# A change to a kernel

A Trainium2 kernel in raw Bass. Each change is traced through the code before it is run; then its result is given, and at the end why.

## The inputs

From the reference program:

~~~python
kernel_name = 'mk_gps_d2_gnn_r8_1b6e70'
~~~

The reference program's inputs, by name, type and shape:

~~~text
x: float32 [2500, 256]
src: int32 [42500]
dst: int32 [42500]
edge_type_8: int32 [42500]
L0_gnn_basis: float32 [4, 256, 256]
L0_gnn_comp: float32 [8, 4]
L0_gnn_loop_weight: float32 [256, 256]
L0_gnn_bias_param: float32 [256]
L0_mix_Wqkv: float32 [768, 256]
L0_mix_bqkv: float32 [768]
L0_mix_Wproj: float32 [256, 256]
L0_mix_bproj: float32 [256]
L0_mix_temperature: float32 [1, 8, 1, 1]
L0_ffn_gate_w: float32 [256, 8]
L0_ffn_gate_b: float32 [8]
L0_ffn_W1: float32 [8, 256, 512]
L0_ffn_b1: float32 [8, 512]
L0_ffn_W2: float32 [8, 512, 256]
L0_ffn_b2: float32 [8, 256]
L1_gnn_W: float32 [8, 256, 64]
L1_gnn_a: float32 [8, 128]
L1_gnn_Wo: float32 [512, 256]
L1_gnn_bo: float32 [256]
L1_mix_Wq: float32 [256, 256]
L1_mix_Wkv: float32 [512, 256]
L1_mix_Wproj: float32 [256, 256]
L1_mix_bproj: float32 [256]
L1_ffn_Wr: float32 [256, 8]
L1_ffn_br: float32 [8]
L1_ffn_W1: float32 [8, 256, 256]
L1_ffn_b1: float32 [8, 256]
L1_ffn_g1: float32 [8, 256]
L1_ffn_be1: float32 [8, 256]
L1_ffn_m1: float32 [8, 256]
L1_ffn_v1: float32 [8, 256]
L1_ffn_W2: float32 [8, 256, 256]
L1_ffn_b2: float32 [8, 256]
L1_ffn_g2: float32 [8, 256]
L1_ffn_be2: float32 [8, 256]
L1_ffn_m2: float32 [8, 256]
L1_ffn_v2: float32 [8, 256]
L1_ffn_Wo: float32 [8, 256, 256]
L1_ffn_bo: float32 [8, 256]
~~~

## The kernel

This version passes the check below. Parts that the changes do not touch are left out, as marked.

~~~python
from contextlib import ExitStack, contextmanager
import concourse.bass as bass
from concourse import mybir
F32 = mybir.dt.float32
F16 = mybir.dt.float16
I32 = mybir.dt.int32
ALU = mybir.AluOpType
ACT = mybir.ActivationFunctionType
AX = mybir.AxisListType.X
ds = bass.ds
P = 128
N = 2500
T = -(-N // P)
NP = T * P
LAST = N - (T - 1) * P
D = 256
K = D // P
E = 42500
EP, EC = 125, 340
assert EP * EC == E
R = 8
NB = 4
CB = EC // T
CW = CB + CB % 2
H = 8
DH = D // H
SUP = 2
UN = 6
NSUP = (E + T * (SUP * P - 1)) // (SUP * P)
NSUP = -(-NSUP // UN) * UN
NSLOT = NSUP * SUP
LN_EPS = 1e-5
# ... lines 33 to 35 left out
GT = 4
NG = T // GT
class Link:
    def __init__(self, eng, sem):
        self.eng, self.sem, self.base, self.k = eng, sem, 0, 0
    def inc(self, ins):
        ins.then_inc(self.sem, 1)
        self.k += 1
    def __call__(self, ins):
        self.inc(ins)
        self.eng.wait_ge(self.sem, self.base + self.k)
# ... lines 47 to 53 left out
        self.base, self.k = start + n * per, 0
def hold(eng, sem, value, held):
    eng.wait_ge(sem, value)
    eng.sem_inc(held, 1)
class Store:
    pass
def tensors(nc, ctx):
    def sb(name, shape, dt=F32):
        return ctx.enter_context(nc.sbuf_tensor(name, shape, dt))
    def ps(name, shape, dt=F32):
        return ctx.enter_context(nc.psum_tensor(name, shape, dt))
    sems = []
    def sem(name):
        sems.append(nc.alloc_semaphore(name))
        return sems[-1]
    @ctx.callback
    def _():
        nc.clear_and_free_semaphores(sems)
        nc.all_engine_barrier()
    return sb, ps, sem
def layernorm_stats(dve, link, st, stats, mean, var, taken=False):
    if not taken:
        with link.loop(T, 1) as t:
            link.inc(dve.bn_stats(stats[:, ds(t * 6, 6)], st.x[:, ds(t * D, D)]))
        dve.wait_ge(link.sem, link.base + link.k)
    s = stats[:, :].rearrange("p (t c) -> p t c", c=6)
    link.inc(dve.tensor_tensor(mean[:, :], s[:, :, 1], s[:, :, 4], ALU.add))
    link.inc(dve.tensor_tensor(s[:, :, 0], s[:, :, 1], s[:, :, 4], ALU.subtract))
    link(dve.tensor_tensor(var[:, :], s[:, :, 2], s[:, :, 5], ALU.add))
    link.inc(dve.tensor_scalar(mean[:, :], mean[:, :], 0.5, None, ALU.mult))
    link.inc(dve.tensor_scalar(var[:, :], var[:, :], 1.0 / D, LN_EPS, ALU.mult, ALU.add))
# ... lines 85 to 91 stand in the diff
        dst_i = sb("dst_i", [EP, EC], I32)
        src_i = sb("src_i", [EP, EC], I32)
# ... lines 94 to 114 stand in the diff
        rstd = sb("rstd", [P, T])
        xn = sb("xn", [P, 3, D])
        xT = sb("xT", [P, XR, D])
        loop_p = sb("loop_p", [P, 2, D])
        basis = sb("basis", [P, NB, K, D])
        comp = sb("comp", [P, R * NB])
# ... lines 121 to 135 stand in the diff
        rstd_ready = sem("rstd_ready")
        centered = sem("centered")
        xn_ready = sem("xn_ready")
# ... lines 139 to 141 left out
        lv_ready = sem("lv_ready")
        qk_ready = sem("qk_ready")
# ... lines 144 to 183 stand in the diff
                if XR <= t < 2 * XR:
                    sp.wait_ge(xT_stored[t - XR], 16)
                    sp.dma_start(st.xT_f[:, t - XR], st.xT_table[(t - XR) * P:(t - XR + 1) * P, :]).then_inc(st.xT_in[t - XR], 16)
            for r in range(XR):
                sp.wait_ge(xT_stored[r], 16 * (T // XR))
            sp.wait_ge(basis_in, 16 * (NB + 2))
# ... lines 190 to 242 stand in the diff
            link.inc(dve.tensor_scalar(src_i[:, :], e_i[:, :], 11, None, ALU.logical_shift_right))
# ... lines 244 to 300 stand in the diff
                    act.wait_ge(lv_ready, t - XR + 1)
                    act.wait_ge(qk_ready, t - XR + 1)
# ... lines 303 to 317 stand in the diff
            act.wait_ge(v1_made, 1)
            for t in range(T):
# ... lines 320 to 328 left out
                nc.scalar.copy(v1_t[:, :, t * (DH + 1):t * (DH + 1) + DH], p_lv[:, t % 2, D:].rearrange("p (h e) -> p h e", h=H))
                nc.scalar.copy(loop_p[:, t % 2], p_lv[:, t % 2, 0:D]).then_inc(lv_used, 1)
                act.wait_ge(qk_ready, t + 1)
# ... lines 332 to 338 stand in the diff
                    pe.wait_ge(xT_ready, t - 1)
# ... lines 340 to 354 stand in the diff
                for out, w, used, ready in ((p_lv, w_lv, lv_used, lv_ready), (p_qk, w_qk, qk_used, qk_ready)):
                    if t >= 2:
# ... lines 357 to 360 left out
def front0(nc, io, st):
    with ExitStack() as ctx:
        sb, ps, sem = tensors(nc, ctx)
# ... lines 364 to 377 left out
        dv = sem("dv1")
# ... lines 379 to 383 left out
        h_copied = sem("h_copied")
        h_stored = [sem(f"h_stored{u}") for u in range(2)]
# ... lines 386 to 391 stand in the diff
        @block.sync
        def _(sp):
            def load(t):
                sp.wait_ge(h_ready, 4 * (t - XR + 1))
                sp.dma_start(xT[:, t % XR], st.xT_table[t * P:(t + 1) * P, :]).then_inc(xT_in[t % XR], 16)
            for t in range(T):
                sp.wait_ge(h_copied, 4 * (t + 1))
                sp.dma_start(st.h_table[t * P:(t + 1) * P, :], h_out[:, t % 2]).then_inc(h_stored[t % 2], 16)
                if t + XR < T:
# ... lines 401 to 406 stand in the diff
            dve.memset(zero[:, :], 0.0).then_inc(zeroed, 1)
            def hots(g, u):
                if g >= 2:
                    dve.wait_ge(hot_used, g - 1)
                wide = [EP, P, CW]
# ... lines 412 to 418 left out
            def squares(t):
                part = qk_t[:, :, t * DH:(t + 1) * DH]
                link(dve.tensor_tensor(sq_t, part, part, ALU.mult))
                link(dve.tensor_reduce(st.nrm[:, :].rearrange("p (g t) -> p g t", g=2 * H)[:, :, t:t + 1], sq_t, AX, ALU.add))
            for t in range(T):
                hots(t, t % 2)
# ... lines 425 to 430 stand in the diff
            scale = float(DH) ** 0.25
# ... lines 432 to 453 left out
        def _(act):
            for t in range(T):
                if t >= 2:
                    act.wait_ge(h_stored[t % 2], 16 * (t // 2))
                for q in range(4):
                    act.wait_ge(h_ready, 4 * t + q + 1)
                    nc.scalar.copy(h_out[:, t % 2, q * 512:(q + 1) * 512], p_h[:, q]).then_inc(h_copied, 1)
            act.wait_ge(ss_ready, 1)
            nc.scalar.activation(st.nrm[:, :], st.nrm[:, :], ACT.Sqrt).then_inc(nrm_ready, 1)
# ... lines 463 to 497 left out
def mix0_and_gather(nc, io, st):
    RING = 6
    BF16 = mybir.dt.bfloat16
    with ExitStack() as ctx:
        sb, ps, sem = tensors(nc, ctx)
# ... lines 503 to 525 left out
        dv = sem("dv2")
        consts = sem("consts2")
# ... lines 528 to 552 left out
        block = ctx.enter_context(nc.Block())
# ... lines 554 to 566 left out
        def _(sp):
            sp.dma_start(st.w_p0[:, :, :], io["wproj0"].rearrange("(k p) o -> p k o", p=P)).then_inc(st.w_in0, 16)
            sp.dma_start(st.b_a0[:, :], io["L0_mix_bproj"].partition_broadcast(P)).then_inc(st.w_in0, 16)
            sp.dma_start(st.b_b0[:, :], io["L0_gnn_bias_param"].partition_broadcast(P)).then_inc(st.w_in0, 16)
            sp.dma_start(st.w_g0[:, :, :], io["L0_ffn_gate_w"].rearrange("(k p) o -> p k o", p=P)).then_inc(st.w_g0_in, 16)
            sp.dma_start(st.b_g0[:, :], io["L0_ffn_gate_b"].partition_broadcast(P)).then_inc(st.w_g0_in, 16)
        @block.gpsimd
        def _(pool):
            for s in range(NBATCH):
                r = s % RING
                if s >= RING:
                    pool.wait_ge(agg_done, GR * (s - RING + 1))
                for j in range(BATCH):
                    at = s * BATCH + j
                    pool.indirect_dma_start(rows[:, r, j], None, st.h_rows,
                                            bass.IndirectOffsetOnAxis(ap=st.row_rel[:, at:at + 1], axis=0)).then_inc(gathered[r], 16)
        @block.vector
        def _(dve):
# ... lines 585 to 599 left out
            for k in range(3):
                part = slice(k * DH, (k + 1) * DH)
                for c in range(2):
                    link.inc(dve.tensor_copy(turn_b[part, c * DH:(c + 1) * DH], st.ident[part, part]))
            dve.wait_ge(dv, link.base + link.k)
# ... lines 605 to 612 left out
            dve.sem_inc(consts, 1)
            def one_hot(s):
                dve.tensor_tensor(oh[:, s % RING], st.iota[:, :].unsqueeze(1).broadcast_to([P, BATCH, P]),
                                  st.dloc[:, s * BATCH:(s + 1) * BATCH].unsqueeze(2).broadcast_to([P, BATCH, P]),
                                  ALU.is_equal).then_inc(oh_ready, 1)
# ... lines 618 to 702 left out
            for p in range(PAIRS):
                keys(HG * p)
                if p:
                    s = kv_batch(p, SEAM)
                    tiles = tiles_of(s)
                    divide(BL * p - 1)
                    sums(s, tiles)
                for m in range(HG):
                    s = kv_batch(p, m)
                    tiles = None if s is None else tiles_of(s)
# ... lines 713 to 718 left out
                for g in range(BL):
                    q = BL * p + g
                    for c in range(CH):
                        s = y_batch(p, g, c)
                        tiles = None if s is None else tiles_of(s)
# ... lines 724 to 904 left out
def out0(nc, io, st):
    NO = 4
    with ExitStack() as ctx:
        sb, ps, sem = tensors(nc, ctx)
# ... lines 909 to 911 left out
        p_t = ps("p_t0", [P, 2, 512])
        p_o = ps("p_o0", [P, NO, 512])
        w_in = st.w_in0
        dv = sem("dv3")
# ... lines 916 to 920 left out
        block = ctx.enter_context(nc.Block())
# ... lines 922 to 984 left out
        sb, ps, sem = tensors(nc, ctx)
        mean = sb("mean_m", [P, T])
        sd = sb("sd_m", [P, T])
        rstd = sb("rstd_m", [P, T])
# ... lines 989 to 999 left out
        upper = sb("upper_m", [P, P])
        ones = sb("ones_m", [P, P])
# ... lines 1002 to 1007 left out
        count = sb("count_m", [P, NE])
        blocks_i = sb("blocks_i_m", [P, NE], I32)
        blocks = sb("blocks_m", [P, NE])
        cum = sb("cum_m", [P, NE])
        base = sb("base_m", [P, NE])
# ... lines 1013 to 1016 left out
        hi = sb("hi_m", [P, NCH])
        lo = sb("lo_m", [P, NCH])
# ... lines 1019 to 1023 left out
        after = sb("after_m", [1, NBM, NE])
        owner = sb("owner_m", [1, NBM])
        p_t = ps("p_t_m", [P, 2, 512])
# ... lines 1027 to 1030 left out
        w_in = st.w_g0_in
        dv = sem("dv_m")
        made = sem("made_m")
        consts = sem("consts_m")
        x_kept = sem("x_kept")
        xn_kept = sem("xn_kept")
        var_ready = sem("var_ready_m")
        sd_ready = sem("sd_ready_m")
        xn_ready = sem("xn_ready_m")
# ... lines 1040 to 1045 left out
        counted = sem("counted_m")
        hot_ready = sem("hot_ready_m")
        inverted = sem("inverted_m")
        block = ctx.enter_context(nc.Block())
        NCONST = 8
# ... lines 1051 to 1171 left out
        def _(act):
            act.wait_ge(var_ready, 1)
            nc.scalar.activation(sd[:, :], sd[:, :], ACT.Sqrt).then_inc(sd_ready, 1)
            for q in range(T // 2):
                act.wait_ge(transposed, q + 1)
                if q > 1:
                    act.wait_ge(gated, 2 * (q - 1))
                nc.scalar.copy(xT[:, q % 2], p_t[:, q % 2]).then_inc(xT_ready, 1)
            act.wait_ge(lg_ready, 1)
            nc.scalar.activation(lg[:, :, :], lg[:, :, :], ACT.Exp).then_inc(ex_ready, 1)
# ... lines 1182 to 1219 left out
        sb, ps, sem = tensors(nc, ctx)
# ... lines 1221 to 1228 left out
        p_t = ps("p_tg", [P, 2, 512])
# ... lines 1230 to 1241 left out
        block = ctx.enter_context(nc.Block())
# ... lines 1243 to 1262 left out
        def _(sp):
            sp.wait_ge(scattered, 16 * NBM)
            for g in range(NBLK):
                sp.dma_start(st.x[:, g * BT * D:(g + 1) * BT * D].rearrange("p (t d) -> p t d", d=D),
                             st.x_acc[g * BT * P:(g + 1) * BT * P, :].rearrange("(t p) d -> p t d", p=P)).then_inc(st.x_back[g], 16)
# ... lines 1268 to 1363 left out
        sb, ps, sem = tensors(nc, ctx)
        stats = sb("stats1", [P, T * 6])
        mean = sb("mean1", [P, T])
        sd = sb("sd1", [P, T])
        rstd = sb("rstd1", [P, T])
# ... lines 1369 to 1385 left out
        ones = sb("ones1", [2 * H, P])
# ... lines 1387 to 1391 left out
        p_t = ps("p_t1", [P, 2, 512])
# ... lines 1393 to 1395 left out
        p_c = ps("p_c1", [P, 2, 512])
        w_in = sem("w_in1")
        dv = sem("dv_front1")
        var_ready = sem("var_ready1")
        sd_ready = sem("sd_ready1")
        wa_ready = sem("wa_ready1")
        xn_ready = sem("xn_ready1")
# ... lines 1403 to 1419 left out
        spread = sem("spread1")
# ... lines 1421 to 1427 left out
        block = ctx.enter_context(nc.Block())
# ... lines 1429 to 1449 left out
        def _(pool):
            pool.memset(st.acc[:, :], 0.0).then_inc(acc_cleared, 1)
            pool.wait_ge(acc_cleared, 1)
# ... lines 1453 to 1464 left out
            def norm(t):
                if t >= 2:
                    dve.wait_ge(transposed, t - 1)
                dve.tensor_scalar(xn[:, t % 2], st.x[:, t * D:(t + 1) * D], mean[:, t:t + 1], rstd[:, t:t + 1],
                                  ALU.subtract, ALU.mult).then_inc(xn_ready, 1)
# ... lines 1470 to 1635 left out
        sb, ps, sem = tensors(nc, ctx)
# ... lines 1637 to 1648 left out
        dv = sem("dv_z")
        sum_ready = sem("sum_ready")
        ln_ready = sem("ln_ready")
        block = ctx.enter_context(nc.Block())
# ... lines 1653 to 1699 left out
        def _(act):
            wide = act.value_load(st.wide_flag[0:1, 0:1], min_val=0, max_val=1)
            with act.If(wide > 0):
                act.wait_ge(sum_ready, 1)
                nc.scalar.activation(zsum[:, :], zsum[:, :], ACT.Ln).then_inc(ln_ready, 1)
# ... lines 1705 to 1727 left out
        sb, ps, sem = tensors(nc, ctx)
# ... lines 1729 to 1741 left out
        dv = sem("dv_g")
# ... lines 1743 to 1756 left out
        block = ctx.enter_context(nc.Block())
        @block.gpsimd
        def _(pool):
            for s in range(NBATCH):
                r = s % RING
                if s >= RING:
                    pool.wait_ge(agg_done, GR * (s - RING + 1))
                for j in range(BATCH):
                    at = s * BATCH + j
                    pool.indirect_dma_start(rows[:, r, j], None, st.g_table,
                                            bass.IndirectOffsetOnAxis(ap=st.row_src[:, at:at + 1], axis=0)).then_inc(gathered[r], 16)
        @block.sync
        def _(sp):
            for s in range(NBATCH):
                if s >= NR:
                    sp.wait_ge(ohT_ready, s - NR + 1)
                if s == 8:
                    sp.dma_start(st.w_o1[:, :, :], io["L1_gnn_Wo"].rearrange("(k p) o -> p k o", p=P)).then_inc(st.w_in1, 16)
                    sp.dma_start(st.w_p1[:, :, :], io["wproj1"].rearrange("(k p) o -> p k o", p=P)).then_inc(st.w_in1, 16)
                    sp.dma_start(st.b_o1[:, :], io["L1_gnn_bo"].partition_broadcast(P)).then_inc(st.w_in1, 16)
                    sp.dma_start(st.b_p1[:, :], io["L1_mix_bproj"].partition_broadcast(P)).then_inc(st.w_in1, 16)
                sp.dma_start(where[:, s % NR], st.d_table[s * BATCH:(s + 1) * BATCH, :].partition_broadcast(P)).then_inc(where_in[s % NR], 16)
# ... lines 1779 to 1913 left out
def out1(nc, io, st):
    with ExitStack() as ctx:
        sb, ps, sem = tensors(nc, ctx)
# ... lines 1917 to 1925 left out
        p_t = ps("p_to", [P, 2, 512])
        p_m = ps("p_mo", [P, 2, 512])
        p_s = ps("p_so", [P, 2, 512])
        p_o = ps("p_oo", [P, 2, 512])
        w_in = st.w_in1
        dv = sem("dvo")
# ... lines 1932 to 1946 left out
        block = ctx.enter_context(nc.Block())
        @block.sync
        def _(sp):
            sp.dma_start(st.w_g[:, :, :], io["L1_ffn_Wr"].rearrange("(k p) o -> p k o", p=P)).then_inc(st.par_in, 16)
            sp.dma_start(st.b_g[:, :], io["L1_ffn_br"].partition_broadcast(P)).then_inc(st.par_in, 16)
            sp.dma_start(st.bo[:, :], io["L1_ffn_bo"]).then_inc(st.par_in, 16)
            for n in PARS:
                sp.dma_start(st.par[n][:, :], io["ffn_" + n]).then_inc(st.par_in, 16)
            for e in range(NE):
                for w, name in ((st.f1, "L1_ffn_W1"), (st.f2, "L1_ffn_W2"), (st.f3, "L1_ffn_Wo")):
                    sp.dma_start(w[:, e], io[name][e].rearrange("(k p) o -> p k o", p=P)).then_inc(st.ffn_w_in[e], 16)
# ... lines 1958 to 2101 left out
def ffn1(nc, io, st):
    with ExitStack() as ctx:
        sb, ps, sem = tensors(nc, ctx)
        par = st.par
        mean = sb("mean_f", [P, T])
        sd = sb("sd_f", [P, T])
        rstd = sb("rstd_f", [P, T])
# ... lines 2109 to 2118 left out
        dv = sem("dv_ffn")
        var_ready = sem("var_ready_f")
        sd_ready = sem("sd_ready_f")
# ... lines 2122 to 2124 left out
        xn_ready = sem("xn_ready_f")
# ... lines 2126 to 2143 left out
        block = ctx.enter_context(nc.Block())
# ... lines 2145 to 2157 left out
        def _(sp):
            for g in range(NBLK - 1):
                sp.wait_ge(y_used, (NE + 1) * (g + 1))
                sp.dma_start(io["out"][g * BT * P:(g + 1) * BT * P, :].rearrange("(t p) d -> p t d", p=P),
                             st.x[:, g * BT * D:(g + 1) * BT * D].rearrange("p (t d) -> p t d", d=D)).then_inc(x_out, 16)
            for j in range(BT):
                t = (NBLK - 1) * BT + j
                r = rows(STEPS - 1, j)
                sp.wait_ge(x_end, j + 1)
                sp.dma_start(io["out"][t * P:t * P + r, :], st.x[0:r, t * D:(t + 1) * D]).then_inc(x_out, 16)
            sp.wait_ge(x_out, 16 * (NBLK - 1 + BT))
        @block.vector
        def _(dve):
# ... lines 2171 to 2173 left out
            def norm(t):
                if t >= 2:
                    dve.wait_ge(turned, t - 1)
                dve.tensor_scalar(xn[:, t % 2], st.x[:, t * D:(t + 1) * D], mean[:, t:t + 1], rstd[:, t:t + 1],
                                  ALU.subtract, ALU.mult).then_inc(xn_ready, 1)
# ... lines 2179 to 2201 left out
            for n in "12":
# ... lines 2203 to 2208 left out
                dve.sem_inc(folded, 1)
# ... lines 2210 to 2250 left out
        def _(act):
            act.wait_ge(var_ready, 1)
            nc.scalar.activation(sd[:, :], sd[:, :], ACT.Sqrt).then_inc(sd_ready, 1)
            act.wait_ge(eps_added, 1)
            for n in "12":
                nc.scalar.activation(par["v" + n][:, :], par["v" + n][:, :], ACT.Sqrt).then_inc(roots, 1)
# ... lines 2257 to 2300 left out
        def _(pe):
            def turn(t):
                out = p_y[:, t // 2, 2 * (t % 2)] if t < BT else p_2[:, 0, 0:D]
                pe.wait_ge(xn_ready, t + 1)
# ... lines 2305 to 2399 left out
def program(nc, io):
    with ExitStack() as ctx:
        st = Store()
        def sb(name, shape, dt=F32):
            return ctx.enter_context(nc.sbuf_tensor(name, shape, dt))
        st.x = sb("x", [P, T * D])
        st.ident = sb("ident", [P, P])
        st.iota = sb("iota", [P, P])
        st.w_g0 = sb("w_g0", [P, K, 8])
        st.b_g0 = sb("b_g0", [P, 8])
        st.w_in0 = ctx.enter_context(nc.semaphore("w_in0"))
        st.w_g0_in = ctx.enter_context(nc.semaphore("w_g0_in"))
        st.rowmask = sb("rowmask", [P, 1])
        st.stats = sb("x_stats", [P, T * 6])
        st.row_rel = sb("row_rel", [P, NSLOT], I32)
        st.row_src = sb("row_src", [P, NSLOT + 2 * SUP], I32)
        st.dloc = sb("dloc", [P, NSLOT + 2 * SUP])
        st.tile_of = sb("tile_of", [1, NSUP + 2], I32)
        st.h_table = nc.dram_tensor("h_table", (NP, R * D), F32).ap()
        st.h_rows = st.h_table.rearrange("n (r d) -> (n r) d", r=R)
        with ExitStack() as layer0:
            st.qk = layer0.enter_context(nc.sbuf_tensor("qk", [P, 2 * H * T * DH], F32))[:, :]
            st.v1 = layer0.enter_context(nc.sbuf_tensor("v1", [P, H * T * (DH + 1)], F32))[:, :]
            st.nrm = layer0.enter_context(nc.sbuf_tensor("nrm", [P, 2 * H * T], F32))
            with ExitStack() as edges:
                st.slot_hi = edges.enter_context(nc.sbuf_tensor("slot_hi", [EP, EC], F32))
                st.slot_lo = edges.enter_context(nc.sbuf_tensor("slot_lo", [EP, T, CW], F16))
                st.rec_hi = edges.enter_context(nc.sbuf_tensor("rec_hi", [EP, T, CW], F16))
                st.rec_lo = edges.enter_context(nc.sbuf_tensor("rec_lo", [EP, T, CW], F16))
                st.iota_s = edges.enter_context(nc.sbuf_tensor("iota_s", [P, NSLOT], F16))
# ... lines 2430 to 2435 stand in the diff
                slots_and_dense(nc, io, st)
                front0(nc, io, st)
            st.w_p0 = layer0.enter_context(nc.sbuf_tensor("w_p0", [P, K, D], F32))
            st.b_a0 = layer0.enter_context(nc.sbuf_tensor("b_a0", [P, D], F32))
# ... lines 2440 to 2442 left out
        st.moe_w_in = ctx.enter_context(nc.semaphore("moe_w_in"))
        st.x_back = [ctx.enter_context(nc.semaphore(f"x_back{g}")) for g in range(NBLK)]
        st.xn_table = nc.dram_tensor("xn_table", (NP, D), F32).ap()
        st.x_acc = nc.dram_tensor("x_acc", (NP + P, D), F32).ap()
# ... lines 2447 to 2457 left out
        st.g_table = nc.dram_tensor("g_table", (NP, ROW1), F32).ap()
        st.d_table = nc.dram_tensor("d_table", (NSLOT, P), mybir.dt.bfloat16).ap()
        st.z_table = nc.dram_tensor("z_table", (NP, H), F32).ap()
        with ExitStack() as gat:
# ... lines 2462 to 2474 left out
            st.w_in1 = gat.enter_context(nc.semaphore("w_in_o1"))
# ... lines 2476 to 2478 left out
            def gat_sb(name, shape):
                return gat.enter_context(nc.sbuf_tensor(name, shape, F32))
            st.ffn_w_in = [gat.enter_context(nc.semaphore(f"ffn_w_in{e}")) for e in range(NE)]
            st.par_in = gat.enter_context(nc.semaphore("par_in"))
# ... lines 2483 to 2508 left out
    io, fed = {}, {}
# ... lines 2510 to 2512 left out
        io[name] = nc.dram_tensor(f"in_{name}", a.shape, _mybir.dt.from_np(a.dtype), kind="ExternalInput").ap()
# ... lines 2514 to 2517 left out
~~~

## The check

Each version is built for the chip and then run in the instruction-level simulator with its race detector on. The run must end, and the outputs must be finite and agree with the reference within bounds. A version can fail by a data race, a semaphore race, a deadlock, NaN or inf, wrong values, a read of memory that it has not written, or a refusal by the build. The simulator fills memory that was never written with NaN and refuses most reads of bytes that still belong to an earlier tile. The race detector takes semaphore waits and drains, with what follows from them, as order. Queue order serves between TensorE's matmuls and transposes, except in the row-tile case below; on another engine it does not order a compute instruction's write after an earlier compute instruction's read, whatever the distance. It also counts as data races, when nothing orders them, two engines on one PSUM bank and 32-partition quadrant, reads included; two matmuls from different row tiles of one tiling mode into one bank and quadrant; and two Pool instructions in which different Q7 cores both read or both write the same 16 partitions, the cores being counted from each operand's start partition. A wait on an engine's compute instruction covers its earlier compute instructions. Most reads of SBUF or PSUM bytes last written under another tensor's name are refused, padding included.

## Change 1, to the kernel above

~~~diff
--- before.py
+++ after.py
@@ -85,7 +85,11 @@
     link(dve.scalar_tensor_tensor(out=s[:, :, 3], in0=s[:, :, 0], scalar=0.25, in1=s[:, :, 0], op0=ALU.mult, op1=ALU.mult))
     link(dve.tensor_tensor(var[:, :], var[:, :], s[:, :, 3], ALU.add))
 XR = 4
-PREFIX_AT = 1
+MARK = 49152.0
+SPREAD = 32 + T
+CQ = T - 1
+PREFIX_AT = 3
+TILES_AT = 5
 def slots_and_dense(nc, io, st):
     with ExitStack() as ctx:
         sb, ps, sem = tensors(nc, ctx)
@@ -94,21 +98,23 @@
         et_i = sb("et_i", [EP, EC], I32)
         e_a = sb("e_a", [EP, EC])
         e_i = sb("e_i", [EP, EC], I32)
-        e_tile = sb("e_tile", [EP, EC])
+        e_tile = sb("e_tile", [EP, EC], F16)
         hot = sb("hot", [EP, T, EC], F16)
-        ones_e = sb("ones_e", [EP, EC], F16)
-        scan = sb("scan", [EP, T, EC])
-        iota_t = sb("iota_t", [P, T])
-        upper = sb("upper", [P, P])
-        ones = sb("ones", [P, P])
-        tcount = sb("tcount", [EP, T])
-        need = sb("need", [P, T])
-        need_i = sb("need_i", [P, T], I32)
-        cum = sb("cum", [P, T])
-        ones_t = sb("ones_t", [P, T])
-        base = sb("base", [P, T])
-        tos = sb("tos", [1, NSUP])
-        sup_i = sb("sup_i", [1, NSUP])
+        pos = sb("pos", [EP, EC])
+        col_at = sb("col_at", [EP, CQ + SPREAD], F16)
+        before = sb("before", [P, P], F16)
+        tiles_before = sb("tiles_before", [P, SPREAD])
+        ones_e = sb("ones_e", [SPREAD, EC], F16)
+        spread = sb("spread", [SPREAD, T, EP], F16)
+        scan = sb("scan", [SPREAD, EC])
+        tcount = sb("tcount", [SPREAD, 1])
+        need = sb("need", [SPREAD, 1])
+        need_i = sb("need_i", [SPREAD, 1], I32)
+        cum = sb("cum", [SPREAD, 1])
+        base = sb("base", [SPREAD, 1])
+        start_i = sb("start_i", [SPREAD, EC], I32)
+        start_h = sb("start_h", [SPREAD, EC], F16)
+        begun = sb("begun", [T, NSUP], F16)
         stats = sb("stats", [P, T * 6])
         mean = sb("mean", [P, T])
         sd = sb("sd", [P, T])
@@ -121,15 +127,15 @@
         w_lv = sb("w_lv", [P, K, 2 * D])
         w_qk = sb("w_qk", [P, K, 2 * D])
         b_qk = sb("b_qk", [P, 2 * D])
-        b_v = sb("b_v", [P, D])
-        cmp_s = scan[0:1, :, :].rearrange("p t c -> p (t c)")[:, 0:NSUP * T].rearrange("p (s t) -> p s t", t=T)
-        p_t = ps("p_c", [P, 2, D])
+        p_c = ps("p_c", [P, 512])
+        p_s = ps("p_s", [P, 512])
         p_x = ps("p_x", [P, 2, 512])
         p_lv = ps("p_lv", [P, 2, 512])
         p_qk = ps("p_qk", [P, 2, 512])
         x_cleared = sem("x_cleared")
         x_in = [sem(f"x_in{g}") for g in range(NG)]
         w_in = sem("w_in")
+        b_in = sem("b_in")
         basis_in = sem("basis_in")
         var_ready = sem("var_ready")
         sd_ready = sem("sd_ready")
@@ -144,40 +150,53 @@
         lv_used = sem("lv_used")
         qk_used = sem("qk_used")
         loop_added = sem("loop_added")
+        qk_added = sem("qk_added")
+        dst_in = sem("dst_in")
         edges_in = sem("edges_in")
         made = sem("made")
         consts = sem("consts")
+        spread_made = sem("spread_made")
         v1_made = sem("v1_made")
-        v_added = sem("v_added")
         dv = sem("dv")
+        tile_hot_ready = sem("tile_hot_ready")
         counted = sem("counted")
+        need_ready = sem("need_ready")
         prefixed = sem("prefixed")
+        begun_ready = sem("begun_ready")
+        tiles_found = sem("tiles_found")
+        tiles_taken = sem("tiles_taken")
+        start_ready = sem("start_ready")
+        slots_put = sem("slots_put")
+        slots_taken = sem("slots_taken")
         block = ctx.enter_context(nc.Block())
-        NCONST = 16
+        NCONST = 13
         qk_t = st.qk.rearrange("p (g n) -> p g n", g=2 * H)
         v1_t = st.v1.rearrange("p (h n) -> p h n", h=H)
         @block.sync
         def _(sp):
-            sp.dma_start(dst_i[:, :], io["dst"].rearrange("(p c) -> p c", p=EP)).then_inc(edges_in, 16)
+            def load_x(g):
+                sp.dma_start(st.x[:, g * GT * D:(g + 1) * GT * D].rearrange("p (t d) -> p t d", d=D),
+                             io["x"][g * GT * P:(g + 1) * GT * P, :].rearrange("(t p) d -> p t d", p=P)).then_inc(x_in[g], 16)
+            load_x(0)
+            sp.dma_start(dst_i[:, :], io["dst"].rearrange("(p c) -> p c", p=EP)).then_inc(dst_in, 16)
+            sp.dma_start(w_lv[:, :, 0:D], io["L0_gnn_loop_weight"].rearrange("(k p) o -> p k o", p=P)).then_inc(w_in, 16)
+            sp.dma_start(w_lv[:, :, D:], io["wqkv0"][:, 2 * D:].rearrange("(k p) o -> p k o", p=P)).then_inc(w_in, 16)
+            sp.dma_start(w_qk[:, :, :], io["wqkv0"][:, 0:2 * D].rearrange("(k p) o -> p k o", p=P)).then_inc(w_in, 16)
             sp.dma_start(src_i[:, :], io["src"].rearrange("(p c) -> p c", p=EP)).then_inc(edges_in, 16)
             sp.dma_start(et_i[:, :], io["edge_type_8"].rearrange("(p c) -> p c", p=EP)).then_inc(edges_in, 16)
-            for g in range(NG - 1):
-                sp.dma_start(st.x[:, g * GT * D:(g + 1) * GT * D].rearrange("p (t d) -> p t d", d=D),
-                             io["x"][g * GT * P:(g + 1) * GT * P, :].rearrange("(t p) d -> p t d", p=P)).then_inc(x_in[g], 16)
+            for g in range(1, NG - 1):
+                load_x(g)
             first = (NG - 1) * GT
             sp.dma_start(st.x[:, first * D:(T - 1) * D].rearrange("p (t d) -> p t d", d=D),
                          io["x"][first * P:(T - 1) * P, :].rearrange("(t p) d -> p t d", p=P)).then_inc(x_in[NG - 1], 16)
             sp.wait_ge(x_cleared, 1)
             sp.dma_start(st.x[0:LAST, (T - 1) * D:T * D], io["x"][(T - 1) * P:N, :]).then_inc(x_in[NG - 1], 16)
-            sp.dma_start(w_lv[:, :, 0:D], io["L0_gnn_loop_weight"].rearrange("(k p) o -> p k o", p=P)).then_inc(w_in, 16)
-            sp.dma_start(w_lv[:, :, D:], io["wqkv0"][:, 2 * D:].rearrange("(k p) o -> p k o", p=P)).then_inc(w_in, 16)
-            sp.dma_start(w_qk[:, :, :], io["wqkv0"][:, 0:2 * D].rearrange("(k p) o -> p k o", p=P)).then_inc(w_in, 16)
-            sp.dma_start(b_qk[:, :], io["L0_mix_bqkv"][0:2 * D].partition_broadcast(P)).then_inc(w_in, 16)
-            sp.dma_start(b_v[:, :], io["L0_mix_bqkv"][2 * D:].partition_broadcast(P)).then_inc(w_in, 16)
+            sp.dma_start(b_qk[:, :], io["L0_mix_bqkv"][0:2 * D].partition_broadcast(P)).then_inc(b_in, 16)
             for b in range(NB):
                 sp.dma_start(basis[:, b], io["L0_gnn_basis"][b].rearrange("(k p) o -> p k o", p=P)).then_inc(basis_in, 16)
             sp.dma_start(comp[:, :], io["L0_gnn_comp"].rearrange("r b -> (r b)").partition_broadcast(P)).then_inc(basis_in, 16)
             sp.dma_start(st.temp[:, :], io["temp0"].partition_broadcast(P)).then_inc(basis_in, 16)
+            sp.dma_start(st.b_v[:, :], io["L0_mix_bqkv"][2 * D:].partition_broadcast(P)).then_inc(st.b_v_in, 16)
             for t in range(T):
                 sp.wait_ge(xT_ready, t + 1)
                 sp.dma_start(st.xT_table[t * P:(t + 1) * P, :], xT[:, t % XR]).then_inc(xT_stored[t % XR], 16)
@@ -190,53 +209,86 @@
         @block.gpsimd
         def _(pool):
             pool.memset(st.x[:, (T - 1) * D:T * D], 0.0).then_inc(x_cleared, 1)
-            pool.iota(iota_t[:, :], pattern=[[1, T]], base=0, channel_multiplier=0, allow_small_or_imprecise_dtypes=True).then_inc(consts, 1)
+            pool.memset(st.ident[:, :], 0.0).then_inc(made, 1)
+            pool.memset(before[:, :], 1.0).then_inc(made, 1)
+            pool.memset(tiles_before[:, :], 1.0).then_inc(made, 1)
+            pool.memset(st.rowmask[:, :], 1.0).then_inc(made, 1)
+            pool.memset(spread[:, :, :], 0.0).then_inc(made, 1)
+            pool.memset(col_at[:, :], 0.0).then_inc(made, 1)
+            pool.wait_ge(made, 6)
+            pool.affine_select(out=st.ident[:, :], in_=st.ident[:, :], compare_op=ALU.not_equal, fill=1.0,
+                               base=0, pattern=[[-1, P]], channel_multiplier=1).then_inc(consts, 1)
+            pool.memset(v1_t.rearrange("p h (t e) -> p h t e", t=T)[:, :, :, DH:DH + 1], 1.0).then_inc(v1_made, 1)
+            pool.memset(col_at[:, CQ:CQ + 1], 1.0).then_inc(consts, 1)
+            pool.memset(col_at[:, CQ + 32:CQ + 33], 1.0).then_inc(consts, 1)
+            pool.affine_select(out=before[:, :], in_=before[:, :], compare_op=ALU.is_gt, fill=0.0,
+                               base=0, pattern=[[1, P]], channel_multiplier=-1).then_inc(made, 1)
+            pool.affine_select(out=tiles_before[:, 0:32], in_=tiles_before[:, 0:32], compare_op=ALU.is_gt, fill=0.0,
+                               base=0, pattern=[[1, 32]], channel_multiplier=-1).then_inc(consts, 1)
+            pool.affine_select(out=tiles_before[:, 32:], in_=tiles_before[:, 32:], compare_op=ALU.is_gt, fill=0.0,
+                               base=0, pattern=[[1, SPREAD - 32]], channel_multiplier=-1).then_inc(consts, 1)
+            pool.wait_ge(made, 7)
+            pool.affine_select(out=before[:, :], in_=before[:, :], compare_op=ALU.not_equal, fill=MARK,
+                               base=0, pattern=[[-1, P]], channel_multiplier=1).then_inc(consts, 1)
             pool.iota(st.iota_s[:, :], pattern=[[1, NSLOT]], base=0, channel_multiplier=0, allow_small_or_imprecise_dtypes=True).then_inc(consts, 1)
+            pool.memset(ones_e[:, :], 1.0).then_inc(consts, 1)
+            pool.affine_select(out=spread[:, :, :], in_=spread[:, :, :], compare_op=ALU.not_equal, fill=1.0,
+                               base=0, pattern=[[-1, T], [0, EP]], channel_multiplier=1).then_inc(made, 1)
+            pool.wait_ge(made, 8)
+            pool.affine_select(out=spread[:, :, :], in_=spread[:, :, :], compare_op=ALU.not_equal, fill=float(SUP * P),
+                               base=-32, pattern=[[-1, T], [0, EP]], channel_multiplier=1).then_inc(spread_made, 1)
+            pool.affine_select(out=st.rowmask[:, :], in_=st.rowmask[:, :], compare_op=ALU.is_gt, fill=0.0,
+                               base=LAST, pattern=[[0, 1]], channel_multiplier=-1).then_inc(consts, 1)
             pool.iota(st.iota[:, :], pattern=[[1, P]], base=0, channel_multiplier=0, allow_small_or_imprecise_dtypes=True).then_inc(consts, 1)
-            pool.iota(sup_i[:, :], pattern=[[1, NSUP]], base=0, channel_multiplier=0, allow_small_or_imprecise_dtypes=True).then_inc(consts, 1)
             pool.memset(st.dloc[:, NSLOT:], -1.0).then_inc(consts, 1)
             pool.memset(st.row_src[:, NSLOT:], 0).then_inc(consts, 1)
             pool.memset(st.tile_of[:, NSUP:], 0).then_inc(consts, 1)
-            pool.memset(st.slot_lo[:, :, CB:], 0.0).then_inc(consts, 1)
-            pool.memset(st.rec_hi[:, :, CB:], 0.0).then_inc(consts, 1)
-            pool.memset(st.rec_lo[:, :, CB:], 0.0).then_inc(consts, 1)
-            pool.memset(ones[:, :], 1.0).then_inc(consts, 1)
-            pool.memset(ones_e[:, :], 1.0).then_inc(consts, 1)
-            pool.memset(ones_t[:, :], 1.0).then_inc(consts, 1)
-            pool.memset(st.ident[:, :], 0.0).then_inc(made, 1)
-            pool.memset(upper[:, :], 1.0).then_inc(made, 1)
-            pool.memset(st.rowmask[:, :], 1.0).then_inc(made, 1)
-            pool.wait_ge(made, 3)
-            pool.affine_select(out=st.ident[:, :], in_=st.ident[:, :], compare_op=ALU.not_equal, fill=1.0,
-                               base=0, pattern=[[-1, P]], channel_multiplier=1).then_inc(consts, 1)
-            pool.affine_select(out=upper[:, :], in_=upper[:, :], compare_op=ALU.is_gt, fill=0.0,
-                               base=0, pattern=[[1, P]], channel_multiplier=-1).then_inc(consts, 1)
-            pool.affine_select(out=st.rowmask[:, :], in_=st.rowmask[:, :], compare_op=ALU.is_gt, fill=0.0,
-                               base=LAST, pattern=[[0, 1]], channel_multiplier=-1).then_inc(consts, 1)
-            pool.memset(st.v1[:, :], 1.0).then_inc(v1_made, 1)
+            pool.memset(st.slot_lo[:, :, CB:], 0.0)
+            pool.memset(st.rec_hi[:, :, CB:], 0.0)
+            pool.memset(st.rec_lo[:, :, CB:], 0.0)
             pool.iota(st.iota_h[:, :, :], pattern=[[1, P], [0, CW]], base=0, channel_multiplier=0, allow_small_or_imprecise_dtypes=True)
-            def add_lv(t):
+            pool.wait_ge(b_in, 16)
+            for t in range(T):
                 pool.wait_ge(lv_used, t + 1)
-                pool.wait_ge(xn_ready, t + 1)
                 x = st.x[:, t * D:(t + 1) * D]
                 pool.tensor_tensor(x, x, loop_p[:, t % 2], ALU.add).then_inc(loop_added, 1)
-                v = v1_t[:, :, t * (DH + 1):t * (DH + 1) + DH]
-                pool.tensor_tensor(v, v, b_v[:, :].rearrange("p (h e) -> p h e", h=H), ALU.add).then_inc(v_added, 1)
-            def add_qk(t):
                 pool.wait_ge(qk_used, t + 1)
                 part = qk_t[:, :, t * DH:(t + 1) * DH]
-                pool.tensor_tensor(part, part, b_qk[:, :].rearrange("p (g e) -> p g e", g=2 * H), ALU.add).then_inc(v_added, 1)
-            pool.wait_ge(w_in, 80)
-            for t in range(T):
-                add_lv(t)
-                add_qk(t)
+                pool.tensor_tensor(part, part, b_qk[:, :].rearrange("p (g e) -> p g e", g=2 * H), ALU.add).then_inc(qk_added, 1)
         @block.vector
         def _(dve):
             link = Link(dve, dv)
-            dve.wait_ge(edges_in, 48)
-            link.inc(dve.tensor_scalar(e_i[:, :], dst_i[:, :], 7, None, ALU.logical_shift_right))
-            link(dve.tensor_scalar(dst_i[:, :], dst_i[:, :], P - 1, None, ALU.bitwise_and))
-            link.inc(dve.tensor_copy(e_tile[:, :], e_i[:, :]))
+            def norm(lo, hi):
+                s = stats[:, lo * 6:hi * 6].rearrange("p (t c) -> p t c", c=6)
+                m, v = mean[:, lo:hi], sd[:, lo:hi]
+                for t in range(lo, hi):
+                    if t % GT == 0:
+                        dve.wait_ge(x_in[t // GT], 16 if t // GT < NG - 1 else 32)
+                    link.inc(dve.bn_stats(stats[:, t * 6:(t + 1) * 6], st.x[:, t * D:(t + 1) * D]))
+                dve.wait_ge(dv, link.base + link.k)
+                link.inc(dve.tensor_tensor(m, s[:, :, 1], s[:, :, 4], ALU.add))
+                link.inc(dve.tensor_tensor(s[:, :, 0], s[:, :, 1], s[:, :, 4], ALU.subtract))
+                link(dve.tensor_tensor(v, s[:, :, 2], s[:, :, 5], ALU.add))
+                link.inc(dve.tensor_scalar(m, m, -0.5, None, ALU.mult))
+                link.inc(dve.tensor_scalar(v, v, 1.0 / D, LN_EPS, ALU.mult, ALU.add))
+                link(dve.scalar_tensor_tensor(out=s[:, :, 3], in0=s[:, :, 0], scalar=0.25, in1=s[:, :, 0], op0=ALU.mult, op1=ALU.mult))
+                link(dve.tensor_tensor(v, v, s[:, :, 3], ALU.add))
+                dve.sem_inc(var_ready, 1)
+            def scaled(lo, hi, n):
+                dve.wait_ge(sd_ready, n)
+                link(dve.reciprocal(rstd[:, lo:hi], sd[:, lo:hi]))
+                dve.sem_inc(rstd_ready, 1)
+            norm(0, GT)
+            dve.wait_ge(dst_in, 16)
+            link(dve.tensor_scalar(e_i[:, :], dst_i[:, :], 7, None, ALU.logical_shift_right))
+            scaled(0, GT, 1)
+            link.inc(dve.tensor_scalar(dst_i[:, :], dst_i[:, :], P - 1, None, ALU.bitwise_and))
+            link(dve.tensor_copy(e_tile[:, :], e_i[:, :]))
+            for t in range(T):
+                last = dve.tensor_scalar(hot[:, t], e_tile[:, :], float(t), None, ALU.is_equal)
+                if t % GT == GT - 1:
+                    last.then_inc(tile_hot_ready, 1)
+            dve.wait_ge(edges_in, 32)
             link(dve.tensor_scalar(e_a[:, :], src_i[:, :], float(R * P), 1.0, ALU.mult, ALU.add))
             link(dve.scalar_tensor_tensor(out=e_a[:, :], in0=et_i[:, :], scalar=float(P), in1=e_a[:, :], op0=ALU.mult, op1=ALU.add))
             link(dve.tensor_tensor(e_i[:, :], e_a[:, :], dst_i[:, :], ALU.add))
@@ -244,57 +296,63 @@
             link(dve.tensor_scalar(et_i[:, :], e_i[:, :], 2047, None, ALU.bitwise_and))
             link.inc(dve.tensor_copy(st.rec_hi[:, :, 0:CB], src_i[:, :].rearrange("p (t c) -> p t c", t=T)))
             link.inc(dve.tensor_copy(st.rec_lo[:, :, 0:CB], et_i[:, :].rearrange("p (t c) -> p t c", t=T)))
-            for g in range(NG):
-                dve.wait_ge(x_in[g], 16 if g < NG - 1 else 32)
-                for t in range(g * GT, (g + 1) * GT):
-                    link.inc(dve.bn_stats(stats[:, t * 6:(t + 1) * 6], st.x[:, t * D:(t + 1) * D]))
-            dve.wait_ge(dv, link.base + link.k)
-            layernorm_stats(dve, link, st, stats, mean, sd, taken=True)
-            dve.sem_inc(var_ready, 1)
-            link(dve.tensor_scalar(mean[:, :], mean[:, :], -1.0, None, ALU.mult))
-            dve.wait_ge(sd_ready, 1)
-            link(dve.reciprocal(rstd[:, :], sd[:, :]))
-            dve.sem_inc(rstd_ready, 1)
+            norm(GT, T)
+            scaled(GT, T, 2)
             dve.wait_ge(consts, NCONST)
-            link(dve.tensor_tensor(hot[:, :, :], e_tile[:, :].unsqueeze(1).broadcast_to([EP, T, EC]),
-                                   iota_t[0:EP, :].unsqueeze(2).broadcast_to([EP, T, EC]), ALU.is_equal))
-            link(dve.tensor_reduce(tcount[:, :], hot[:, :, :], AX, ALU.add))
-            dve.sem_inc(counted, 1)
-            dve.wait_ge(basis_in, 16 * (NB + 2))
-            for r in range(R):
-                out = st.w_rel[:, :, r * D:(r + 1) * D]
-                for b in range(NB):
-                    c = comp[:, r * NB + b:r * NB + b + 1]
-                    if b == 0:
-                        link(dve.tensor_scalar(out, basis[:, b], c, None, ALU.mult))
-                    else:
-                        link(dve.scalar_tensor_tensor(out=out, in0=basis[:, b], scalar=c, in1=out, op0=ALU.mult, op1=ALU.add))
-            dve.wait_ge(prefixed, 1)
-            link(dve.tensor_scalar(need_i[:, :], p_t[:, 0, 0:T], float(SUP * P - 1), None, ALU.add))
+            count = p_c[0:SPREAD, 0:EC]
+            dve.wait_ge(counted, 1)
+            link(dve.tensor_reduce(tcount[:, :], count, AX, ALU.add))
+            link(dve.tensor_scalar(need_i[:, :], tcount[:, :], float(SUP * P - 1), None, ALU.add))
             link(dve.tensor_scalar(need_i[:, :], need_i[:, :], 8, None, ALU.logical_shift_right))
             link(dve.tensor_copy(need[:, :], need_i[:, :]))
-            link(dve.tensor_tensor_scan(cum[:, :], ones_t[:, :], need[:, :], 0.0, ALU.mult, ALU.add))
-            link(dve.tensor_tensor(cum[:, :], cum[:, :], need[:, :], ALU.subtract))
-            link(dve.tensor_scalar(base[:, :], cum[:, :], float(SUP * P), -1.0, ALU.mult, ALU.add))
-            link(dve.tensor_tensor(base[0:EP, :], base[0:EP, :], p_t[0:EP, 1, 0:T], ALU.add))
-            link(dve.tensor_tensor(cmp_s, cum[0:1, :].unsqueeze(1).broadcast_to([1, NSUP, T]),
-                                   sup_i[:, :].unsqueeze(2).broadcast_to([1, NSUP, T]), ALU.is_le))
-            link(dve.tensor_reduce(tos[:, :], cmp_s, AX, ALU.add))
-            link(dve.tensor_scalar(st.tile_of[:, 0:NSUP], tos[:, :], -1.0, None, ALU.add))
+            dve.sem_inc(need_ready, 1)
+            link.inc(dve.tensor_tensor_scan(scan[:, :], ones_e[:, :], count, 0.0, ALU.mult, ALU.add))
+            dve.wait_ge(prefixed, 1)
+            link.inc(dve.tensor_copy(cum[:, :], p_c[0:SPREAD, EC:EC + 1]))
+            link(dve.tensor_scalar(base[:, :], p_c[0:SPREAD, EC:EC + 1], float(SUP * P), None, ALU.mult))
+            link.inc(dve.scalar_tensor_tensor(out=start_i[:, :], in0=scan[:, :], scalar=base[:, 0:1], in1=count, op0=ALU.add, op1=ALU.subtract))
+            link(dve.tensor_scalar(begun[:, :], st.iota_s[0:T, 0:NSUP], cum[0:T, 0:1], None, ALU.is_ge))
+            dve.sem_inc(begun_ready, 1)
+            link.inc(dve.tensor_scalar(start_i[0:32, :], start_i[0:32, :], SUP * P - 1, None, ALU.bitwise_and))
+            link(dve.tensor_scalar(start_i[32:, :], start_i[32:, :], 8, None, ALU.logical_shift_right))
+            link(dve.tensor_copy(start_h[:, :], start_i[:, :]))
+            dve.sem_inc(start_ready, 1)
+            def relation(n):
+                r, b = n // NB, n % NB
+                out = st.w_rel[:, :, r * D:(r + 1) * D]
+                c = comp[:, r * NB + b:r * NB + b + 1]
+                if b == 0:
+                    link(dve.tensor_scalar(out, basis[:, b], c, None, ALU.mult))
+                else:
+                    link(dve.scalar_tensor_tensor(out=out, in0=basis[:, b], scalar=c, in1=out, op0=ALU.mult, op1=ALU.add))
+            dve.wait_ge(tiles_found, 1)
+            dve.tensor_scalar(st.tile_of[:, 0:NSUP], p_c[0:1, 0:NSUP], -1.0, None, ALU.add).then_inc(tiles_taken, 1)
+            dve.wait_ge(basis_in, 16 * (NB + 2))
+            done = 0
             for t in range(T):
-                link.inc(dve.tensor_tensor_scan(scan[:, t], ones_e[:, :], hot[:, t], base[0:EP, t:t + 1], ALU.mult, ALU.add))
-            dve.wait_ge(dv, link.base + link.k)
-            link(dve.tensor_tensor(scan[:, :, :], scan[:, :, :], hot[:, :, :], ALU.mult))
-            link(dve.tensor_reduce(e_a[:, :], scan[:, :, :].rearrange("p t c -> p c t"), AX, ALU.add))
-            link(dve.tensor_copy(dst_i[:, :], e_a[:, :]))
+                dve.wait_ge(slots_put, t + 1)
+                if t == 0:
+                    link.inc(dve.tensor_copy(pos[:, :], p_s[0:EP, 0:EC]))
+                else:
+                    link.inc(dve.tensor_tensor(pos[:, :], pos[:, :], (p_s, p_c)[t % 2][0:EP, 0:EC], ALU.max))
+                dve.wait_ge(dv, link.base + link.k)
+                dve.sem_inc(slots_taken, 1)
+                if t % 2:
+                    for n in range(done, done + 3):
+                        relation(n)
+                    done += 3
+            link(dve.tensor_scalar(dst_i[:, :], pos[:, :], -MARK, None, ALU.add))
             link.inc(dve.tensor_scalar(src_i[:, :], dst_i[:, :], 7, None, ALU.logical_shift_right))
             link(dve.tensor_scalar(et_i[:, :], dst_i[:, :], P - 1, None, ALU.bitwise_and))
             link.inc(dve.tensor_copy(st.slot_hi[:, :], src_i[:, :]))
             link(dve.tensor_copy(st.slot_lo[:, :, 0:CB], et_i[:, :].rearrange("p (t c) -> p t c", t=T)))
+            for n in range(done, R * NB):
+                relation(n)
         @block.scalar
         def _(act):
-            act.wait_ge(var_ready, 1)
-            nc.scalar.activation(sd[:, :], sd[:, :], ACT.Sqrt).then_inc(sd_ready, 1)
+            def deviation(lo, hi, n):
+                act.wait_ge(var_ready, n)
+                nc.scalar.activation(sd[:, lo:hi], sd[:, lo:hi], ACT.Sqrt).then_inc(sd_ready, 1)
             def turned(t):
                 act.wait_ge(transposed, t + 1)
                 if t >= XR:
@@ -303,15 +361,19 @@
                     act.wait_ge(xT_stored[t % XR], 16 * (t // XR))
                 nc.scalar.copy(xT[:, t % XR], p_x[:, t % 2, 0:D]).then_inc(xT_ready, 1)
             def center(t):
+                if t == GT:
+                    deviation(GT, T, 2)
+                    act.wait_ge(rstd_ready, 2)
                 if t >= 3:
                     act.wait_ge(transposed, t - 2)
                 nc.scalar.activation(xn[:, t % 3], st.x[:, t * D:(t + 1) * D], ACT.Identity, bias=mean[:, t:t + 1]).then_inc(centered, 1)
             def scaled(t):
                 act.wait_ge(centered, t + 1)
                 nc.scalar.activation(xn[:, t % 3], xn[:, t % 3], ACT.Copy, scale=rstd[:, t:t + 1]).then_inc(xn_ready, 1)
-            act.wait_ge(rstd_ready, 1)
+            deviation(0, GT, 1)
             center(0)
             center(1)
+            act.wait_ge(rstd_ready, 1)
             scaled(0)
             scaled(1)
             turned(0)
@@ -332,7 +394,7 @@
                 nc.scalar.copy(qk_t[:, :, t * DH:(t + 1) * DH], p_qk[:, t % 2].rearrange("p (g e) -> p g e", g=2 * H)).then_inc(qk_used, 1)
         @block.tensor
         def _(pe):
-            pe.wait_ge(consts, NCONST)
+            pe.wait_ge(consts, 1)
             def turn(t):
                 pe.wait_ge(xn_ready, t + 1)
                 if t >= 2:
@@ -340,15 +402,41 @@
                 for k in range(K):
                     last = pe.transpose(p_x[:, t % 2, k * P:(k + 1) * P], xn[:, t % 3, k * P:(k + 1) * P], st.ident[:, :])
                 last.then_inc(transposed, 1)
+            def count():
+                pe.wait_ge(consts, NCONST)
+                for t in range(T):
+                    if t % GT == 0:
+                        pe.wait_ge(tile_hot_ready, t // GT + 1)
+                    last = pe.matmul(p_c[0:SPREAD, 0:EC], col_at[:, CQ - t:CQ - t + SPREAD], hot[:, t], start=t == 0, stop=t == T - 1)
+                last.then_inc(counted, 1)
             def prefix():
-                pe.wait_ge(counted, 1)
-                pe.matmul(p_t[:, 0, 0:T], ones[0:EP, :], tcount[:, :], start=True, stop=True)
-                pe.matmul(p_t[0:EP, 1, 0:T], upper[0:EP, 0:EP], tcount[:, :], start=True, stop=True).then_inc(prefixed, 1)
+                pe.wait_ge(need_ready, 1)
+                pe.matmul(p_c[0:SPREAD, EC:EC + 1], tiles_before[0:T, :], need[0:T, :], start=True, stop=True).then_inc(prefixed, 1)
+            def tiles():
+                pe.wait_ge(begun_ready, 1)
+                pe.wait_ge(start_ready, 1)
+                pe.matmul(p_c[0:1, 0:NSUP], ones_e[0:T, 0:1], begun[:, :], start=True, stop=True).then_inc(tiles_found, 1)
+            def put(t):
+                if t >= 2:
+                    pe.wait_ge(slots_taken, t - 1)
+                elif t:
+                    pe.wait_ge(tiles_taken, 1)
+                out = (p_s, p_c)[t % 2][0:EP, 0:EC]
+                pe.matmul(out, before[0:EP, 0:EP], hot[:, t], start=True, stop=False)
+                pe.matmul(out, spread[:, t], start_h[:, :], start=False, stop=True).then_inc(slots_put, 1)
             turn(0)
-            pe.wait_ge(w_in, 80)
+            pe.wait_ge(w_in, 48)
             for t in range(T):
+                if t == 1:
+                    count()
                 if t == PREFIX_AT:
                     prefix()
+                if t == TILES_AT:
+                    tiles()
+                    pe.wait_ge(spread_made, 1)
+                if TILES_AT <= t < TILES_AT + T // 2:
+                    put(2 * (t - TILES_AT))
+                    put(2 * (t - TILES_AT) + 1)
                 if t + 1 < T:
                     turn(t + 1)
                 pe.wait_ge(xT_ready, t + 1)
@@ -386,6 +474,7 @@
         hot_ready = sem("hot_ready")
         hot_used = sem("hot_used")
         rec_ready = sem("rec_ready")
+        v_added = sem("v_added")
         block = ctx.enter_context(nc.Block())
         qk_t = st.qk.rearrange("p (g n) -> p g n", g=2 * H)
         v1_t = st.v1.rearrange("p (h n) -> p h n", h=H)
@@ -401,6 +490,12 @@
                     load(t + XR)
             for u in range(2):
                 sp.wait_ge(h_stored[u], 16 * (T // 2))
+        @block.gpsimd
+        def _(pool):
+            pool.wait_ge(st.b_v_in, 16)
+            for t in range(T):
+                v = v1_t[:, :, t * (DH + 1):t * (DH + 1) + DH]
+                pool.tensor_tensor(v, v, st.b_v[:, :].rearrange("p (h e) -> p h e", h=H), ALU.add).then_inc(v_added, 1)
         @block.vector
         def _(dve):
             link = Link(dve, dv)
@@ -425,6 +520,7 @@
                 if t:
                     squares(t - 1)
             squares(T - 1)
+            dve.wait_ge(v_added, T)
             tail = v1_t[:, :, (T - 1) * (DH + 1):T * (DH + 1)]
             link(dve.tensor_scalar(tail, tail, st.rowmask[:, 0:1], None, ALU.mult))
             dve.sem_inc(ss_ready, 1)
@@ -2430,6 +2526,8 @@
                 st.iota_h = edges.enter_context(nc.sbuf_tensor("iota_h", [EP, P, CW], F16))
                 st.w_rel = edges.enter_context(nc.sbuf_tensor("w_rel", [P, K, R * D], F32))
                 st.temp = edges.enter_context(nc.sbuf_tensor("temp", [P, H], F32))
+                st.b_v = edges.enter_context(nc.sbuf_tensor("b_v", [P, D], F32))
+                st.b_v_in = ctx.enter_context(nc.semaphore("b_v_in"))
                 st.xT_table = nc.dram_tensor("xT_table", (NP, D), F32).ap()
                 st.xT_f = edges.enter_context(nc.sbuf_tensor("xT_f", [P, XR, D], F32))
                 st.xT_in = [ctx.enter_context(nc.semaphore(f"xT_in{r}")) for r in range(XR)]
~~~

### Trace

1. Hunks in order.
- Constants: MARK = 49152, SPREAD = 52, CQ = 19, PREFIX_AT = 3, TILES_AT = 5.
- SBUF: F16 `e_tile`, `col_at` [125,71], `before`, `spread` [52,20,125], `start_h`, `begun`; F32 `tiles_before`, `scan`, `pos`.
- PSUM: `p_t` becomes `p_c` and `p_s`, one bank each. New semaphores; NCONST = 13.
- SP: weights earlier (`w_in` 48), `dst_in`, `b_in`, `st.b_v_in`.
- Pool: constants reordered; `xn_ready` wait removed; v bias leaves; `v1` memset only on column DH.
- DVE: `norm` in two parts, `hot` by tile, counts from `p_c`, `pos` by max.
- ACT: `deviation`; `rstd_ready` wait moved.
- PE: `count`, `prefix`, `tiles`, `put`.
- `front0`: Pool v bias, `v_added`. `program`: `st.b_v`, `st.b_v_in`.

2. Space and counts. PSUM: `p_c` 1 + `p_s` 1 + `p_x` 2 + `p_lv` 2 + `p_qk` 2 = 8 banks. SBUF loses the 27,200-byte `scan` and gains about 5,000 (`spread`) plus small tiles, so it shrinks. `consts` increments: ident, col_at twice, tiles_before twice, before, iota_s, ones_e, rowmask, iota, dloc, row_src, tile_of = 13, equal to NCONST. `made`: six memsets, then 7 (`before`), 8 (`spread`), matching the waits 6, 7, 8. DMA totals: `w_in` 3×16 = 48, `edges_in` 32, `dst_in` 16, `b_in` 16; each wait asks for the full count.

3. Can `pe.wait_ge(consts, 1)` be met by something other than the ident select? All increments come from Pool, and the ident `affine_select` is the first of them on that queue; the check lets a wait on an engine's compute instruction cover its earlier compute instructions. Value 1 belongs to ident.

4. Pool neighbours. The check counts two Pool instructions, when nothing orders them, in which different Q7 cores both read or both write the same 16 partitions, the cores being counted from each operand's start partition. Every new Pool operand (`col_at`, `tiles_before`, `spread`, `before`, `v1_t`) starts at partition 0, so core k has the same partitions each time. Rewrites of one tensor sit behind `made` waits 6, 7 and 8; the two `tiles_before` selects and two `col_at` memsets hit disjoint columns.

5. Removed `pool.wait_ge(xn_ready, t + 1)`: Pool overwrites `st.x` tile t, read by ACT `center(t)` and DVE `bn_stats`. `lv_used` t+1 comes from an ACT copy that needs PE's lv(t), which needs `xT_ready` t+1, which needs `transposed` t+1 and `xn_ready` t+1. `center(t)` followed `var_ready` 1 (t<4) or `rstd_ready` 2. The chain of waits orders both reads before the add.

6. Mean. `m` is scaled by -0.5, replacing 0.5 then -1. `center(0)` follows `deviation(0, GT, 1)`, whose `act.wait_ge(var_ready, 1)` comes after the final `link(...)` of `norm`. `scaled(0)` waits `rstd_ready` 1; tiles from 4 wait `rstd_ready` 2. `sd[:, 0:4]` and `sd[:, 4:20]` are disjoint.

7. Deadlock? DVE `scaled(GT, T, 2)` needs ACT at `center(4)`, then DVE waits `counted`, then PE waits `need_ready` at t = 3. ACT's loop body (lines 320 to 328) is left out. The prologue centres tiles 0 and 1, so `center(4)` falls at trip 2 if the lead of two holds; it needs `transposed` 2 (issued at PE t = 0) and `qk_ready` 2 (PE t = 1). PE's `count()` at t = 1 needs only `consts`, whose increments all come from Pool and wait for nothing of DVE, and `tile_hot_ready` 5, issued before `norm(GT, T)`. PE t = 2 waits `xn_ready` 4, already reachable. No cycle shows in the printed lines.

8. Bank `p_c`, access by access.
- `count` writes [0:52, 0:340], increments `counted`; DVE waits, reduces, then increments `need_ready`.
- Next on DVE: `link.inc(dve.tensor_tensor_scan(scan[:, :], ones_e[:, :], count, ...))`. It is issued after `dve.sem_inc(need_ready, 1)` and reads `p_c[0:52, 0:340]`, quadrants 0 and 1.
- PE `prefix`: `pe.wait_ge(need_ready, 1)`, then `pe.matmul(p_c[0:SPREAD, EC:EC + 1], ...)`, column 340 of the same 2 KiB bank, partitions 0 to 51, quadrants 0 and 1.
- Does anything order the scan against that matmul? The scan needs no wait after `need_ready`. `dve.wait_ge(prefixed, 1)` stands after the scan, so it orders only the DVE instructions after it, such as `cum`, `base` and `start_i`. PE's other waits before `prefix` at t = 3 are `need_ready`, ACT's semaphores and `consts`; ACT's last DVE dependence is `rstd_ready` 2, incremented before the scan. None covers the scan, and the scan does not wait on `prefixed`.
- The Trainium skill, "PSUM — Partial Sum Buffer", states that two engines on one bank and quadrant collide even at disjoint columns, and the check counts that pair as a data race. A DVE read and a PE write share bank `p_c`, quadrants 0 and 1, with no order either way.

9. Rest of `p_c`. `tiles` waits `begun_ready` and `start_ready`, both after the linked reads of `count` and column 340. `put(1)` waits `tiles_taken` 1, incremented by the `tile_of` read. `put(t)` waits `slots_taken` t-1: put(2) after the read of put(0) in `p_s`; put(19) waits 18, after DVE's trip 17 in `p_c`. DVE reads bank t%2 while PE writes the other. These are ordered.

10. Row tiles in `put`. The two matmuls have K = 125 and K = 52, both starting at partition 0, so they are not two row tiles of one mode; the second has `start=False` and adds where the first set the bits.

11. DVE operands. `start_i` takes one PSUM input (`count`), legal. `start_i[32:, :]` starts at partition 32, 20 partitions. `link.inc` on `start_i` is closed by the `link` on `begun`. `dst_i` in-place masking follows linked reads, and `link(tensor_copy(e_tile...))` covers it. `hot` writes are covered by `tile_hot_ready` every fourth tile. `begun` reads `iota_s[0:20, 0:192]` after `consts` 13.

12. Values. `pos` = MARK·hot + earlier rows + start_low + 256·start_high. Non-matching tiles give at most 192·256 - 1 plus under 125; slots total NSUP·256 = 49152, and a matching entry is at least MARK. Tiles use at most about 186 supers, so non-matching entries stay below MARK. 49152 and values ≤255 are exact in F16. `tile_of` = tiles begun - 1. The numbers hold.

13. `front0`. Pool adds `st.b_v` after `b_v_in` 16; DVE waits `v_added` 20 before `tail`. `v1` column DH comes from the memset, other columns from ACT copies for all 20 tiles. The three unsignalled pad memsets precede later Pool instructions that signal, and are read in a later block.

14. Weighing. One fault stands: the scan's read of `p_c` and `prefix`'s write to column 340 of that bank lack any semaphore between them, which the detector judges by order and so meets on every schedule. No build refusal or earlier cycle was found in the printed lines. The run is expected to stop on a PSUM bank data race at `prefix`.

Verdict before the run: it fails with a data race (chance of passing: 6 in 100).

### Result

The version failed with a data race.

~~~text
PsumBankConflict: PSUM bank conflict (core 0): DVE READ(p_c) and the earlier PE WRITE(p_c) both use PSUM bank 0, partitions 0-31, and nothing orders them: the earlier instruction is PE instruction #41 and engine DVE is only synchronized with PE instructions through #34.
Prior Instruction I-880 :  PE Matmult wait:S[need_ready]>=1 out=[dt.float32@p_c_set+340:[[512, 52], [1, 1]]] in=[dt.float32@need_set:[[1, 20], [1, 1]], dt.float32@tiles_before_set:[[52, 20], [1, 52]]] start_tensor_calc=True stop_tensor_calc=True tile_size=(32, 64) tile_position=(0, 0)  update:S[prefixed]++1
Current Instruction I-356 : DVE TensorScalarPtr out=[dt.float32@scan_set:[[340, 52], [1, 340]]] in=[dt.float16@ones_e_set:[[340, 52], [1, 340]], 0, dt.float32@p_c_set:[[512, 52], [1, 340]]] op0=AluOpType.mult reverse0=False op1=AluOpType.add reverse1=False apply_transpose=False is_tensor_scalar_addr=False is_scalar_tensor_tensor=True is_tensor_tensor_scan=True negate_second_output=False  update:S[dv]++1
~~~

## Trying a fix

Step 8 found this fault. PE #41, I-880, writes `p_c` column 340 after `need_ready`; DVE I-356, the `scan` read, is synchronized only through PE #34. The message names partitions 0-31. The increment must follow the completed scan.

~~~diff
--- before.py
+++ after.py
@@ -306,6 +306,6 @@
             link(dve.tensor_scalar(need_i[:, :], need_i[:, :], 8, None, ALU.logical_shift_right))
             link(dve.tensor_copy(need[:, :], need_i[:, :]))
+            link(dve.tensor_tensor_scan(scan[:, :], ones_e[:, :], count, 0.0, ALU.mult, ALU.add))
             dve.sem_inc(need_ready, 1)
-            link.inc(dve.tensor_tensor_scan(scan[:, :], ones_e[:, :], count, 0.0, ALU.mult, ALU.add))
             dve.wait_ge(prefixed, 1)
             link.inc(dve.tensor_copy(cum[:, :], p_c[0:SPREAD, EC:EC + 1]))
~~~

The `link` call waits for the scan before `need_ready` rises, so the column 340 matmul follows every earlier DVE read of `p_c`. The later read for `start_i` stands behind `prefixed`. No semaphore, total or buffer changes, and the scan needs nothing from the prefix matmul, so no cycle is added. The remaining risk is a fault that this race hid, in `tiles`, `put` or the omitted parts; a pass is likely. Chance of passing: 86 in 100.

The patched version passed the check.

The run confirms that no race and no fault hidden by it is left for the check; the patched version was not run on a chip. The patch cures the fault: `need_ready` now rises only after the completed scan. It gives up the overlap of the scan with `prefix`, and keeps the rest of the change. Sending the prefix sums to a column of `p_s`, unused until `put(0)`, would be another place to mend.

## Why change 1 failed

The scan is issued right after the increment that releases the matmul, and neither waits for the other, so a chip could be harmed: overlap raises `PSUM_COLLISION` and the reader may get wrong data (not run). Before the change, DVE read `p_t` only after `dve.wait_ge(prefixed, 1)`.

The trace in hindsight. The forecast before the first run was right, and step 8 decided it. Steps 11 and 12 take NSUP as 192, which is false: (42500 + 20·255) // 256 = 185, rounded up to a multiple of 6, gives NSUP = 186. So `begun` reads `iota_s[0:20, 0:186]`, and the slots total 186·256 = 47616, not 49152. The conclusion of step 12 survives, since 47616 lies below MARK. Step 8's list of PE's waits also omits the printed waits on `w_in` and `tile_hot_ready`; neither covers the scan.

Step 7 rested on a guess about ACT's left-out loop body ("if the lead of two holds"), and step 8's list of PE's other waits partly on left-out lines. The message confirms the missing order. The pass of the patched version settles, for the check only, the deadlock doubt of step 7, the row-tile question of step 10 and the values of step 12. The trace named no second fault, and none showed.

To carry over. When a small matmul result is packed into spare columns of a PSUM bank that another engine still uses, check every read and write of that engine in the same bank and quadrant. Each must be ordered either before the matmul, by having completed when the releasing increment rises, or after it, by a wait on its completion. Disjoint columns give no protection within one bank and quadrant.
